# A change to a kernel

A Trainium2 kernel in Tile for eight cores. Each change is traced through the code before it is run; then its result is given, and at the end why.

## The inputs

From the reference program:

~~~python
kernel_name = 'mk_macaron_d1_jaxref_r4_72aa84'
~~~

The reference program's inputs, by name, type and shape, before any split over the cores:

~~~text
L0_attn_x: bfloat16 [8, 512, 512]
L0_attn_W_q: bfloat16 [512, 512]
L0_attn_W_k: bfloat16 [512, 128]
L0_attn_W_v: bfloat16 [512, 128]
L0_attn_W_o: bfloat16 [512, 512]
L0_ffn_w_gate: bfloat16 [512, 2048]
L0_ffn_w_up: bfloat16 [512, 2048]
L0_ffn_w_down: bfloat16 [2048, 512]
~~~

## The kernel

This version passes the check below.

~~~python
import numpy as np
import concourse.bass as bass
from concourse import mybir
BF = mybir.dt.bfloat16
F16 = mybir.dt.float16
F32 = mybir.dt.float32
I16 = mybir.dt.int16
U16 = mybir.dt.uint16
Alu = mybir.AluOpType
Act = mybir.ActivationFunctionType
AX = mybir.AxisListType.X
D, S, I = 512, 512, 2048
EPS = 1e-5
def input_shard_spec():
    return {"L0_attn_x": (("core_a", "core_b", "hbm"), None, None)}
def _tables():
    half = 16
    freqs = 1.0 / 10000.0 ** (np.arange(half, dtype=np.float32) / half)
    ang = np.arange(S, dtype=np.float32)[:, None] * freqs[None, :]
    cos, sin = np.cos(ang).astype(np.float32), np.sin(ang).astype(np.float32)
    c = np.zeros((32, S), np.float32)
    s = np.zeros((32, S), np.float32)
    c[0::2], c[1::2] = cos.T, cos.T
    s[0::2], s[1::2] = -sin.T, sin.T
    swap = np.zeros((128, 128), np.float32)
    for i in range(128):
        swap[i, i ^ 1] = 1.0
    r = np.float32(32.0 ** -0.25)
    return np.tile(c, (4, 1)) * r, np.tile(s, (4, 1)) * r, swap, np.eye(128, dtype=np.float32)
def kernel(tc, ins, outs):
    nc = tc.nc
    x_in = ins["L0_attn_x"]
    out = outs[0]
    V, A, G, PE = nc.vector, nc.scalar, nc.gpsimd, nc.tensor
    const = tc.sbuf_pool(name="const", bufs=1)
    work = tc.sbuf_pool(name="work", bufs=2)
    psum = tc.psum_pool(name="psum", bufs=1)
    with const as cp, work as wp, psum as pp, tc.manual_schedule():
        xb = [cp.tile([128, D], BF, name=f"xb{t}") for t in range(4)]
        xr = x_in[0].rearrange("(t p) d -> t p d", p=128)
        ctab, stab, swapm, eye = _tables()
        ident = cp.tile([128, 128], F16, name="ident")
        swp = cp.tile([128, 128], F16, name="swp")
        cos_t = cp.tile([128, S], F16, name="cos_t")
        sin_t = cp.tile([128, S], F16, name="sin_t")
        wg = [cp.tile([128, 4, 512], BF, name=f"wg{b}") for b in range(4)]
        wu = [cp.tile([128, 4, 512], BF, name=f"wu{b}") for b in range(4)]
        wd = [cp.tile([128, 4, 512], BF, name=f"wd{b}") for b in range(4)]
        wq = cp.tile([128, 4, 512], BF, name="wq")
        wk = cp.tile([128, 4, 128], BF, name="wk")
        wv = cp.tile([128, 4, 128], BF, name="wv")
        wo = cp.tile([128, 4, 512], BF, name="wo")
        gr = ins["L0_ffn_w_gate"].rearrange("(k p) i -> p k i", p=128)
        ur = ins["L0_ffn_w_up"].rearrange("(k p) i -> p k i", p=128)
        dr = ins["L0_ffn_w_down"].rearrange("(b p j) h -> b p j h", p=128, j=4)
        def ld_g(e, b):
            e.dma_start(out=wg[b][:], in_=gr[:, :, b * 512:(b + 1) * 512])
        def ld_u(e, b):
            e.dma_start(out=wu[b][:], in_=ur[:, :, b * 512:(b + 1) * 512])
        def ld_d(e, b):
            e.dma_start(out=wd[b][:], in_=dr[b])
        def ld_w(e, dst, name):
            e.dma_start(out=dst[:], in_=ins[name].rearrange("(k p) i -> p k i", p=128))
        sy, sc = nc.sync, nc.scalar
        sy.dma_start(out=xb[0][:], in_=xr[0])
        sc.dma_start(out=xb[1][:], in_=xr[1])
        G.dma_start(out=ident[:], in_=nc.inline_tensor(eye, name="eye_c")[:, :])
        ld_g(sy, 0)
        ld_u(sc, 0)
        sy.dma_start(out=xb[2][:], in_=xr[2])
        sy.dma_start(out=xb[3][:], in_=xr[3])
        ld_g(sy, 1)
        ld_u(sy, 1)
        ld_d(sy, 0)
        ld_g(sy, 2)
        ld_u(sy, 2)
        ld_d(sy, 1)
        ld_g(sy, 3)
        ld_u(sy, 3)
        ld_d(sy, 2)
        ld_d(sy, 3)
        ld_w(sy, wk, "L0_attn_W_k")
        ld_w(sy, wq, "L0_attn_W_q")
        ld_w(sy, wv, "L0_attn_W_v")
        ld_w(sy, wo, "L0_attn_W_o")
        G.dma_start(out=swp[:], in_=nc.inline_tensor(swapm, name="swap_c")[:, :])
        G.dma_start(out=cos_t[:], in_=nc.inline_tensor(ctab, name="cos_c")[:, :])
        G.dma_start(out=sin_t[:], in_=nc.inline_tensor(stab, name="sin_c")[:, :])
        nhalf = cp.tile([128, 1], F32, name="nhalf")
        G.memset(nhalf[:], -0.5)
        warm = cp.tile([128, 1], F32, name="warm")
        A.activation(warm[:], nhalf[:], Act.Silu)
        vv = cp.tile([128, 4, 4, 33], F16, name="vv")
        turn = [0]
        def bank(tag="sa"):
            return pp.tile([128, 512], F32, name=tag, tag=tag, bufs=4 if tag == "sa" else 2)
        def bank2():
            turn[0] = (turn[0] + 1) % 3
            tag = "sb" if turn[0] == 0 else "sa"
            return [bank(tag), bank(tag)]
        def acc_tile(i, shape):
            return pp.tile(shape, F32, name=f"acc{i}", tag=f"acc{i}", bufs=1)
        def ln_stats(src):
            st = wp.tile([128, 6], F32, name="bnst", tag="bnst", bufs=3)
            V.bn_stats(st[:], src)
            return src, st
        def ln_rstd(sv):
            src, st = sv
            mv = wp.tile([128, 2], F32, name="bnmv", tag="bnmv", bufs=3)
            rs = wp.tile([128, 2], F32, name="bnrs", tag="bnrs", bufs=3)
            V.bn_aggr(mv[:], st[:])
            V.tensor_scalar(rs[:, 0:1], mv[:, 1:2], EPS, None, Alu.add)
            G.tensor_tensor(rs[:, 1:2], rs[:, 0:1], nhalf[:], Alu.pow)
            return src, mv, rs
        def ln_norm(sv):
            src, mv, rs = sv
            xn = wp.tile([128, D], F16, name="xn", tag="xn", bufs=3)
            V.tensor_scalar(xn[:], src, mv[:, 0:1], rs[:, 1:2], Alu.subtract, Alu.mult)
            return xn
        def ln_a(*srcs):
            sv = [ln_stats(x) for x in srcs]
            sv = [ln_rstd(x) for x in sv]
            return [ln_norm(x) for x in sv]
        def t_tile(tag="sa"):
            return pp.tile([128, 4, 128], F16, name="tp", tag=tag, bufs={"sa": 4, "sb": 2}.get(tag, 1))
        def ln_b(xn, dstT, t, tag="sa"):
            tp = t_tile(tag)
            for k in range(4):
                PE.transpose(tp[:, k, :], xn[:, k * 128:(k + 1) * 128], ident[:])
            A.copy(dstT[:, :, t * 128:(t + 1) * 128], tp[:])
        class Ffn:
            def __init__(self, xT, c0, n, tanh=False):
                self.xT, self.c0, self.n, self.tanh = xT, c0, n, tanh
                self.s, self.hs = {}, {}
            def mm(self, ps, w, b, j0, js):
                n = self.n
                lw = w[b][:].rearrange("p k (c j) -> p k j c", j=4)
                for j in js:
                    for k in range(4):
                        PE.matmul(ps[:, j * n:(j + 1) * n], lhsT=lw[:, k, j0 + j, :],
                                  rhs=self.xT[:, k, self.c0:self.c0 + n], start=(k == 0), stop=(k == 3))
            def gu(self, b):
                n, J = self.n, 512 // self.n
                s16 = wp.tile([128, 4, n], F16, name="s16", tag="s16", bufs=3)
                u16 = wp.tile([128, 4, n], F16, name="u16", tag="u16", bufs=2)
                for j0 in range(0, 4, J):
                    gp, up = bank2()
                    self.mm(gp, wg, b, j0, range(J))
                    A.activation(s16[:, j0:j0 + J, :], gp[:].rearrange("p (j n) -> p j n", j=J), Act.Silu)
                    self.mm(up, wu, b, j0, range(J))
                    A.copy(u16[:, j0:j0 + J, :], up[:].rearrange("p (j n) -> p j n", j=J))
                self.s[b] = s16, u16
            def gu_steps(self, b):
                n = self.n
                s16 = wp.tile([128, 4, n], F16, name="s16", tag="s16", bufs=3)
                u16 = wp.tile([128, 4, n], F16, name="u16", tag="u16", bufs=2)
                self.s[b] = s16, u16
                gp = bank("sb")
                gv = gp[:].rearrange("p (j n) -> p j n", j=4)
                self.mm(gp, wg, b, 0, (0, 1))
                yield 1
                self.mm(gp, wg, b, 0, (2, 3))
                if self.tanh:
                    t16 = wp.tile([128, 4, n], F16, name="t16", tag="t16", bufs=1)
                    g16 = wp.tile([128, 4, n], F16, name="g16", tag="g16", bufs=1)
                    A.activation(t16[:], gv, Act.Tanh, scale=0.5)
                    A.copy(g16[:], gv)
                    G.tensor_tensor(t16[:], t16[:], g16[:], Alu.mult)
                    G.tensor_tensor(t16[:], t16[:], g16[:], Alu.add)
                else:
                    A.activation(s16[:], gv, Act.Silu)
                yield 1
                up = bank("sb")
                self.mm(up, wu, b, 0, (0, 1))
                yield 1
                self.mm(up, wu, b, 0, (2, 3))
                A.copy(u16[:], up[:].rearrange("p (j n) -> p j n", j=4))
                if self.tanh:
                    G.tensor_tensor(s16[:], t16[:], u16[:], Alu.mult)
                yield 1
            def sp(self, b, hmul=None):
                for _ in self.sp_steps(b, hmul):
                    pass
            def sp_steps(self, b, hmul=None):
                n = self.n
                s16, u16 = self.s.pop(b)
                if self.tanh:
                    h = s16
                else:
                    h = wp.tile([128, 4, n], F16, name="h", tag="h", bufs=2)
                    V.tensor_tensor(h[:], s16[:], u16[:], Alu.mult)
                ab = wp.tile([128, 7, n], F16, name="ab", tag="ab", bufs=2)
                V.tensor_single_scalar(ab[:, 0:4, :].bitcast(U16), h[:].bitcast(U16), 0x7FFF, Alu.bitwise_and)
                V.tensor_scalar(ab[:, 4:7, :].bitcast(I16), ab[:, 0:3, :].bitcast(I16), 1, None, Alu.add)
                yield 1
                mx = wp.tile([128, 2, 2, n], F16, name="mx", tag="mx", bufs=1)
                V.tensor_tensor(mx[:, 0], ab[:, 2:5:2, :], ab[:, 3:6:2, :], Alu.max)
                V.tensor_tensor(mx[:, 1], ab[:, 2:5:2, :], ab[:, 3:6:2, :], Alu.min)
                yield 1
                th = wp.tile([128, 2, 2, n], F16, name="th", tag="th", bufs=1)
                a0 = ab[:, 1:5, :]
                pr = bass.AP(a0.tensor, a0.offset, [list(a0.ap[0]), [2 * n, 2], [3 * n, 2], [1, n]])
                def bc(i):
                    return mx[:, i].unsqueeze(2).to_broadcast([128, 2, 2, n])
                V.tensor_tensor(th[:], pr, bc(0), Alu.min)
                yield 1
                V.tensor_tensor(th[:], th[:], bc(1), Alu.max)
                mk = wp.tile([128, 4, n], F16, name="mk", tag="mk", bufs=2)
                V.tensor_tensor(mk[:], ab[:, 0:4, :], th[:].rearrange("p a b n -> p (a b) n"), Alu.is_ge)
                hs = wp.tile([128, 4, n], F16, name="hs", tag="hs", bufs=4)
                (hmul or G).tensor_tensor(hs[:], mk[:], h[:], Alu.mult)
                self.hs[b] = hs
                yield 1
            def dn(self, b, accs):
                hs = self.hs.pop(b)
                for tt, acc in enumerate(accs):
                    for j in range(4):
                        PE.matmul(acc[:], lhsT=hs[:, j, tt * 128:(tt + 1) * 128], rhs=wd[b][:, j, :],
                                  start=(b == 0 and j == 0), stop=(b == 3 and j == 3))
        x1 = [cp.tile([128, D], F32, name=f"x1_{t}") for t in range(4)]
        x2 = [cp.tile([128, D], F32, name=f"x2_{t}") for t in range(4)]
        xT1 = cp.tile([128, 4, S], F16, name="xT1")
        xT2 = cp.tile([128, 4, S], F16, name="xT2")
        xT3 = xT1
        qT = [cp.tile([128, S], F16, name=f"qT{m}") for m in range(4)]
        kz = [cp.tile([128, S], F16, name=f"kz{g}") for g in range(4)]
        def rope_proj(dst, lw, c0):
            n = 256
            ps = bank()
            for k in range(4):
                PE.matmul(ps[:, 0:n], lhsT=lw(k), rhs=xT2[:, k, c0:c0 + n], start=(k == 0), stop=(k == 3))
            q16 = wp.tile([128, n], F16, name="q16", tag="q16", bufs=4)
            A.copy(q16[:], ps[:, 0:n])
            return q16, dst, c0
        def rope_fin(st):
            q16, dst, c0 = st
            n = 256
            ps = bank("sb")
            PE.matmul(ps[:, 0:n], lhsT=swp[:], rhs=q16[:], start=True, stop=True)
            t1 = wp.tile([128, n], F16, name="t1", tag="t1", bufs=2)
            t2 = wp.tile([128, n], F16, name="t2", tag="t2", bufs=2)
            G.tensor_tensor(t1[:], q16[:], cos_t[:, c0:c0 + n], Alu.mult)
            V.tensor_tensor(t2[:], ps[:, 0:n], sin_t[:, c0:c0 + n], Alu.mult)
            if dst is None:
                for g in range(4):
                    r = slice(32 * g, 32 * g + 32)
                    V.tensor_tensor(kz[g][r, c0:c0 + n], t1[r, :], t2[r, :], Alu.add)
            else:
                V.tensor_tensor(dst[:, c0:c0 + n], t1[:], t2[:], Alu.add)
        def k_proj(half):
            return rope_proj(None, lambda k: wk[:, k, :], half * 256)
        def q_proj(half, m):
            return rope_proj(qT[m], lambda k: wq[:, k, m * 128:(m + 1) * 128], half * 256)
        def v_proj(t):
            ps = bank()
            for k in range(4):
                PE.matmul(ps[:, 0:128], lhsT=xT2[:, k, t * 128:(t + 1) * 128], rhs=wv[:, k, :], start=(k == 0), stop=(k == 3))
            A.copy(vv[:, t, :, 0:32], ps[:, 0:128].rearrange("p (g d) -> p g d", g=4))
        def two():
            return [acc_tile(i, [128, 512]) for i in range(2)]
        def emit1(t0, acc):
            for i in range(2):
                V.scalar_tensor_tensor(x1[t0 + i][:], acc[i][:], 0.5, xb[t0 + i][:], Alu.mult, Alu.add)
            return ln_a(x1[t0][:], x1[t0 + 1][:])
        fa, fb = Ffn(xT1, 0, 256), Ffn(xT1, 256, 256)
        xn = ln_a(xb[0][:], xb[1][:])
        for t in range(2):
            ln_b(xn[t], xT1, t)
        fa.gu(0)
        xn = ln_a(xb[2][:], xb[3][:])
        for g in range(4):
            G.memset(kz[g][:], 0.0)
        G.memset(vv[:], 1.0)
        fa.sp(0)
        for t in range(2):
            ln_b(xn[t], xT1, 2 + t)
        fa.gu(1)
        fa.sp(1)
        fa.gu(2)
        acc = two()
        fa.dn(0, acc)
        fa.sp(2)
        fa.gu(3)
        fa.dn(1, acc)
        fa.sp(3)
        fb.gu(0)
        fa.dn(2, acc)
        fb.sp(0)
        fb.gu(1)
        fa.dn(3, acc)
        xn = emit1(0, acc)
        fb.sp(1)
        fb.gu(2)
        acc = two()
        fb.dn(0, acc)
        fb.sp(2)
        fb.gu(3)
        A.activation(warm[:], nhalf[:], Act.Exp)
        fb.dn(1, acc)
        for t in range(2):
            ln_b(xn[t], xT2, t)
        fb.sp(3, V)
        kp = k_proj(0)
        qp = [q_proj(0, m) for m in range(2)]
        fb.dn(2, acc)
        rope_fin(kp)
        v_proj(0)
        v_proj(1)
        fb.dn(3, acc)
        xn = emit1(2, acc)
        rope_fin(qp[0])
        qp += [q_proj(0, m) for m in range(2, 4)]
        for i in range(1, 4):
            rope_fin(qp[i])
        for t in range(2):
            ln_b(xn[t], xT2, 2 + t)
        kp = k_proj(1)
        v_proj(2)
        rope_fin(kp)
        v_proj(3)
        pend, av, o16 = {}, {}, {}
        cur = {}
        def score(t, m, g):
            if g == 0:
                cur["p"] = wp.tile([128, 4, 512], F16, name="p16", tag="p16", bufs=3)
                cur["n"] = wp.tile([128, 4], F32, name="nm", tag="nm", bufs=4)
            p16, nm = cur["p"], cur["n"]
            ps = bank()
            PE.matmul(ps[:], lhsT=qT[m][:, t * 128:(t + 1) * 128], rhs=kz[g][:], start=True, stop=True)
            V.tensor_reduce(nm[:, g:g + 1], ps[:], AX, Alu.max, negate=True)
            A.activation(p16[:, g, :], ps[:], Act.Exp, bias=nm[:, g:g + 1])
            if g == 3:
                pT = wp.tile([128, 16, 128], F16, name="pT", tag="pT", bufs=3)
                nc.sync.dma_start_transpose(pT[:], p16[:].rearrange("p g k -> p (g k)"))
                pend[t, m] = pT
        def av_steps(t, m):
            if m == 0:
                o16[t] = wp.tile([128, 16, 32], F16, name="o16", tag="o16", bufs=2)
            if m % 2 == 0:
                av[0] = acc_tile(1, [128, 8, 33])
            a = av[0]
            pT = pend.pop((t, m))
            for g in range(4):
                for kt in range(4):
                    PE.matmul(a[:, 4 * (m % 2) + g, :], lhsT=pT[:, 4 * g + kt, :], rhs=vv[:, kt, g, :],
                              start=(kt == 0), stop=(kt == 3))
                if g < 3:
                    yield 1
            if m % 2 == 1:
                rc = wp.tile([128, 8], F32, name="rc", tag="rc", bufs=2)
                V.reciprocal(rc[:], a[:, :, 32])
                V.tensor_tensor(o16[t][:, 4 * m - 4:4 * m + 4, :], a[:, :, 0:32],
                                rc[:].unsqueeze(2).to_broadcast([128, 8, 32]), Alu.mult)
            yield 1
        def fin_steps(t):
            tag = ("sb", "acc0", "sa", "sa")[t]
            tp = t_tile(tag)
            of = o16.pop(t)[:].rearrange("p h d -> p (h d)")
            for k in range(4):
                PE.transpose(tp[:, k, :], of[:, k * 128:(k + 1) * 128], ident[:])
            oT = wp.tile([128, 4, 128], F16, name="oT", tag="oT", bufs=2)
            A.copy(oT[:], tp[:])
            yield 1
            ps = acc_tile(0, [128, 512]) if tag == "acc0" else bank(tag)
            for k in range(4):
                PE.matmul(ps[:], lhsT=oT[:, k, :], rhs=wo[:, k, :], start=(k == 0), stop=(k == 3))
            yield 1
            V.tensor_tensor(x2[t][:], ps[:], x1[t][:], Alu.add)
            sv = ln_stats(x2[t][:])
            yield 1
            sv = ln_rstd(sv)
            yield 1
            xn = ln_norm(sv)
            yield 1
            ln_b(xn, xT3, t, tag)
        def q_steps(m):
            qp = q_proj(1, m)
            yield 1
            rope_fin(qp)
        yb = xb
        every = [cp.tile([128, 8, D], BF, name=f"every{t}") for t in range(4)]
        f2 = [Ffn(xT3, t * 128, 128, tanh=(t < 2)) for t in range(4)]
        acc2 = {}
        def emit2(t):
            V.scalar_tensor_tensor(yb[t][:], acc2[t][:], 0.25 if f2[t].tanh else 0.5, x2[t][:], Alu.mult, Alu.add)
        def fdn(t, b):
            if b == 0:
                acc2[t] = acc_tile(1 if t == 3 else 0, [128, 512])
            f2[t].dn(b, [acc2[t]])
            if b == 3:
                emit2(t)
        LAG = 2
        FIRST = 4 * (LAG + 6) + 2
        live, spq, dnq, at = [], [], [], {}
        def start(sub, g):
            at.setdefault(sub, []).append(g)
        def dn_steps(i):
            t, b = divmod(i, 4)
            if b == 0:
                acc2[t] = acc_tile(1 if t == 2 else 0, [128, 512])
            hs = f2[t].hs.pop(b)
            for j in range(4):
                PE.matmul(acc2[t][:], lhsT=hs[:, j, :], rhs=wd[b][:, j, :],
                          start=(b == 0 and j == 0), stop=(b == 3 and j == 3))
                if j < 3:
                    yield 1
            if b == 3:
                yield 1
                emit2(t)
                done.append(t)
        done = []
        for s in range(16):
            start(4 * (s + LAG), av_steps(s // 4, s % 4))
        for t in range(4):
            start(4 * (4 * t + 4 + LAG), fin_steps(t))
        for m in range(4):
            start(4 + 6 * m, q_steps(m))
        for u in range(16):
            start(FIRST + 4 * u, f2[u // 4].gu_steps(u % 4))
        sp_at = {FIRST + 4 * u + (8 if u < 8 else 4): u for u in range(7)}
        for u in range(7, 16):
            sp_at[FIRST + 4 * u + (7 if u == 7 else 5)] = u
        def run_sub(i):
            if i < 64:
                score(i // 16, i // 4 % 4, i % 4)
            live.extend(at.pop(i, []))
            if i in sp_at:
                u = sp_at.pop(i)
                spq.append((u, f2[u // 4].sp_steps(u % 4, V if u >= 8 else None)))
            for g in list(live):
                if not next(g, 0):
                    live.remove(g)
            for _ in range(len(spq)):
                u, g = spq[0]
                if not next(g, 0):
                    spq.pop(0)
                    dnq.append((i + 2 if u < 8 else i + 1, dn_steps(u)))
                    if not spq:
                        break
            if dnq and dnq[0][0] <= i and not next(dnq[0][1], 0):
                dnq.pop(0)
        OPEN = 76
        for i in range(OPEN):
            if i == FIRST + 32:
                A.activation(warm[:], nhalf[:], Act.Silu)
            run_sub(i)
        orr = out.rearrange("r (t p) d -> t p r d", p=128)
        with tc.collective(replica_groups=[list(range(8))], shared_outs=[e[:] for e in every], sems=4) as cc:
            incs = {}
            def send(t):
                incs[t] = cc.remote_dma_broadcast_einops(every[t][:], yb[t][:], remote_sem=cc.sems[t], repeat="R p f -> S p R f")
            def recv(t):
                cc.wait_inc(cc.sems[t], incs[t], acquire=[every[t][:]])
                nc.sync.dma_start(out=orr[t], in_=every[t][:])
            i, got = OPEN, {}
            while at or live or spq or dnq or sp_at:
                run_sub(i)
                for t in done:
                    if t not in incs:
                        send(t)
                        got[t] = i + 8
                for t in list(got):
                    if got[t] <= i and t < 2:
                        recv(t)
                        got.pop(t)
                i += 1
            for t in range(4):
                if t not in incs:
                    send(t)
            for t in sorted(set(got) | {3}):
                recv(t)
~~~

## The check

Each version is built for the chip and then run in the instruction-level simulator with its race detector on. The run must end, and the outputs must be finite and agree with the reference within bounds. A version can fail by a data race, a semaphore race, a deadlock, NaN or inf, wrong values, a read of memory that it has not written, or a refusal by the build. The simulator fills memory that was never written with NaN and refuses most reads of bytes that still belong to an earlier tile. Tile gives a tile its slot at its first write; tiles of one tag take their slots in the order in which the code first writes them, while other ready work may be reordered; a deadlock over slots is found when the kernel is built. The race detector takes semaphore waits and drains, with what follows from them, as order. Queue order serves between TensorE's matmuls and transposes, except in the row-tile case below; on another engine it does not order a compute instruction's write after an earlier compute instruction's read, whatever the distance. It also counts as data races, when nothing orders them, two engines on one PSUM bank and 32-partition quadrant, reads included; two matmuls from different row tiles of one tiling mode into one bank and quadrant; and two Pool instructions in which different Q7 cores both read or both write the same 16 partitions, the cores being counted from each operand's start partition. A wait on an engine's compute instruction covers its earlier compute instructions. Most reads of SBUF or PSUM bytes last written under another tensor's name are refused, padding included.

## Change 1, to the kernel above

~~~diff
--- before.py
+++ after.py
@@ -361,6 +361,7 @@
             oT = wp.tile([128, 4, 128], F16, name="oT", tag="oT", bufs=2)
             A.copy(oT[:], tp[:])
             yield 1
+            yield 1
             ps = acc_tile(0, [128, 512]) if tag == "acc0" else bank(tag)
             for k in range(4):
                 PE.matmul(ps[:], lhsT=oT[:, k, :], rhs=wo[:, k, :], start=(k == 0), stop=(k == 3))
@@ -410,9 +411,9 @@
                 done.append(t)
         done = []
         for s in range(16):
-            start(4 * (s + LAG), av_steps(s // 4, s % 4))
+            start(4 * (s + LAG) + (2 if s % 2 else 3), av_steps(s // 4, s % 4))
         for t in range(4):
-            start(4 * (4 * t + 4 + LAG), fin_steps(t))
+            start(16 * t + 27, fin_steps(t))
         for m in range(4):
             start(4 + 6 * m, q_steps(m))
         for u in range(16):
~~~

### Trace

1. The hunks, in order.
 - Hunk 1 adds a second bare `yield 1` in `fin_steps` after `A.copy(oT[:], tp[:])`. Everything after it (the `ps` tile, x2 add, rstd, norm, `ln_b`) moves one sub-step later. Tags touched: "sb", "acc0", "sa", oT, bnst, bnmv, bnrs, xn.
 - Hunk 2a starts `av_steps` for step s at 4s+11 (s even) or 4s+10 (s odd), instead of 4s+8. Tags touched: acc1, pT, o16, rc.
 - Hunk 2b starts `fin_steps(t)` at 16t+27, instead of 16t+24.

2. `av_steps` has four working calls.
 - s=0 runs at subs 11..14, s=1 at 14..17, s=2 at 19..22, s=15 at 70..73.
 - Does the overlap at 14 mix two accumulation groups in one bank? `live` keeps insertion order, so s=0 issues its g=3 group to the end before s=1 issues g=0. Each group closes with `stop=(kt == 3)`, and TensorE matmuls complete in program order. s=1 finds `av[0]` set at 11. Closed.

3. Is acc1 still held when s=2 takes a new tile at 19? The reciprocal and multiply of s=1 were issued at 17, ahead of the new first write. The first `dn_steps` for t=2 also uses acc1. u=8 enters `sp_at` at 34+32+5=71, ends at 75 and starts dn at 76, after the av of s=15 at 73. Closed.

4. pT has three buffers. pT of s is written at 4s+3 and last read by 4s+14; pT of s+3 is written at 4s+15. The last reader is issued before the reuse, so that rotation holds.

5. o16[t] gets its last write from s=4t+3 at 16t+25, and `fin_steps(t)` pops it at 16t+27. The producer is traced first.

6. `fin_steps(t)` is counted from 16t+27: transposes and oT copy at +27, an empty call at +28, the wo matmuls at +29, x2 and stats at +30, rstd at +31, norm at +32, `ln_b` at +33. FIRST = 4*(2+6)+2 = 34, so `gu_steps` for tile t begins at 34+16t. `ln_b` writes xT3 one sub earlier: 33/34, 49/50, 65/66, 81/82. Write-before-read order holds in the text.

7. Slots for t=0, tag "sb" (2 buffers): tiles at 27, 29, 33. The last `rope_fin` of `q_steps` is at 23, and gu takes "sb" from 34. No clash.

8. Slots for t=1, tag "acc0" with `bufs=1`: `tp` at 43, `ps` at 45, and the `ln_b` tile at 49. When does `dn_steps` first write acc0?
 - `acc2[t] = acc_tile(1 if t == 2 else 0, ...)` gives acc0 for t=0.
 - u=0 enters `sp_at` at 34+8=42, takes calls at 42, 43, 44, 45, and ends at 46. `dnq.append((i + 2 ...` makes it 48.
 - At 48 the first dn call writes acc2[0] in acc0.
 - That is before `ln_b(xn, xT3, 1, "acc0")` at 49. Before the change `ln_b` came at 45, ahead of 48.

9. Can the tile at 49 get the slot? acc2[0] is accumulated by u=0..3 and read by `emit2(0)`, issued after the u=3 dn. u=3 enters sp at 54, ends at 58, and its dn starts about 60. So the transposes at 49 need acc0 free, and acc0 is freed only after matmuls placed behind them on TensorE. The kernel is under `tc.manual_schedule()`, so the written order is taken as the queue order. The transposes wait for `emit2(0)`, `emit2(0)` waits for the u=1..3 matmuls, and those sit behind the transposes. That is a cycle.

10. Could reordering break it? The dn matmuls of t=0 do not depend on xT3 of t=1 by data, so a free scheduler could hoist them. The manual schedule speaks against that; the printed lines do not define its exact behaviour.

11. t=2 and t=3 use "sa" with four buffers. Their tiles are short-lived among the scores, and no long-lived holder shares that tag.

12. Weighing: the av shifts and read-after-write orders hold. The one-buffer acc0 tag is now claimed by the t=0 down-projection accumulator at 48, one sub before the t=1 transposes need it at 49. A slot cycle found at build is the forecast, with freedom to reorder as the remaining doubt.

Verdict before the run: it deadlocks (chance of passing: 8 in 100).

### Result

The version deadlocked.

~~~text
concourse.bass_interp.DeadlockException: Deadlock detected!
Tile tp_1669 (needed by I-1670, InstMatmult from kernel.py::129) is waiting for a slot of tag 'acc0' of pool 'psum' (bufs=1); all of that tag's slots are held by acc0_1663.
If the tiles on a line above must be live at the same time, raise bufs= for their tag or give some of them another tag.
Core 0, ins I-1671, InstMatmult from kernel.py::129 deadlocked waiting for instruction I-1670, InstMatmult from kernel.py::129 to start in instruction I-1671
Core 0, ins I-1672, InstMatmult from kernel.py::129 deadlocked waiting for instruction I-1670, InstMatmult from kernel.py::129 to start in instruction I-1672
Core 0, ins I-1674, InstTensorCopy from kernel.py::130 deadlocked waiting for instruction I-1670, InstMatmult from kernel.py::129 to complete in instruction I-1674
Core 0, ins I-1674, InstTensorCopy from kernel.py::130 deadlocked waiting for instruction I-1671, InstMatmult from kernel.py::129 to complete in instruction I-1674
Core 0, ins I-1674, InstTensorCopy from kernel.py::130 deadlocked waiting for instruction I-1673, InstMatmult 
~~~

## Trying a fix

Steps 8 and 9 found it: tp_1669 is the t=1 transpose tile of `ln_b` at sub-step 49, and acc0_1663, which holds the single acc0 slot, is acc2[0] from 48. Starting `fin_steps` at 16t+26 keeps both delays and puts `ln_b` at 48, where `live` runs before `dnq`.

~~~diff
--- before.py
+++ after.py
@@ -414,5 +414,5 @@
             start(4 * (s + LAG) + (2 if s % 2 else 3), av_steps(s // 4, s % 4))
         for t in range(4):
-            start(16 * t + 27, fin_steps(t))
+            start(16 * t + 26, fin_steps(t))
         for m in range(4):
             start(4 + 6 * m, q_steps(m))
~~~

The t=1 transposes and their copy now precede the first down-projection write at 48, so acc0 is free for both in turn. The margin is small: o16[t] is finished at 16t+25 and popped at 16t+26. The xT3 writes at 32, 48, 64 and 80 precede their readers at 34, 50, 66 and 82. No tile or byte is added. A second, hidden slot fault is the remaining risk and looks unlikely. Chance of passing: 93 in 100.

The patched version passed the check.

The pass confirms that starting `fin_steps` one sub-step earlier removes the slot cycle and that no second fault was behind it; the patched version was not run on a chip. The patch cures the fault. It gives up one sub-step of the shifted start, leaving 16t+26, and keeps the second `yield 1` and the `av_steps` shifts. The `i + 2 if u < 8` in `run_sub` is another place, untried.

## Why change 1 failed

A later tile of a one-buffer tag gets its slot only when the earlier tile has had its last use, so work that this last use needs must not be queued behind the later tile's first write. This follows from the slot order in the check and from the message. Before the change, the written order protected these lines: tile 1's `ln_b` had borrowed and returned the slot before the accumulator took it. No program is produced.

The trace in hindsight. Steps 8 and 9 decided it. The result settles step 10's doubt: the build did not hoist the down-projection matmuls.

Step 3 is false in "ends at 75 and starts dn at 76". With u=9 joining at 75, u=8 makes its third and fourth calls there and is exhausted at 76, so its `dn_steps` is eligible from 77. The queue holds it until 82, behind u=7, whose `emit2(1)` falls at 81. The closing of that step stands, as the av of s=15 ends at 73.

Step 11 is false in "among the scores" for most of those tiles: the last score is issued at 63, so only tile 2's at 59 and 61 stand among them, and those at 65, 75, 77 and 81 come after. Its finding on the tag stands.

Steps 9 and 10 rested on a guess about how `tc.manual_schedule()` orders TensorE work. No second fault was named, and the patched version showed none.

To carry over. When a change delays a helper that borrows a one-buffer tag, recount the sub in which the tag's long-lived accumulator is first written, and check that in the written order each borrower still comes either before it or after the accumulator's last read.
